# Layer 1 expert gathers: new homes for four of the eight gather slots, and the waits in front of them

A Trainium2 kernel in raw Bass, reviewed for correctness before it was run.

## The reference

~~~python
import numpy as np
import jax
import jax.numpy as jnp
def _softmax(x, axis=-1):
    return jax.nn.softmax(x, axis=axis)
def _gelu(x):
    return jax.nn.gelu(x, approximate=True)
def _silu(x):
    return jax.nn.silu(x)
def _sigmoid(x):
    return jax.nn.sigmoid(x)
def _layernorm(x, axis=-1, eps=1e-05):
    m = jnp.mean(x, axis=axis, keepdims=True)
    v = jnp.var(x, axis=axis, keepdims=True)
    return (x - m) / jnp.sqrt(v + eps)
def _scatter_add(tgt, idx, src, axis=0):
    return tgt.at[idx].add(src)
def _segment_sum(src, seg, n):
    return jax.ops.segment_sum(src, seg, n)
kernel_name = 'mk_recurrent_d2_jaxref_r8_f7e1cc'
def setup_inputs(seed: int=0):
    np.random.seed(seed)
    _w = jnp.asarray
    def _L0_attn_setup():
        import jax, jax.numpy as jnp
        import numpy as np
        D_MODEL = 256
        N_HEADS = 16
        HEAD_DIM = D_MODEL // N_HEADS
        BATCH = 2
        SEQ = 256
        def apply_rope(x):
            b, h, t, d = x.shape
            half = d // 2
            pos = jnp.arange(t, dtype=x.dtype)[:, None]
            inv_freq = 1.0 / 10000.0 ** (jnp.arange(half, dtype=x.dtype) / half)
            angles = pos * inv_freq[None, :]
            sin = jnp.sin(angles)[None, None]
            cos = jnp.cos(angles)[None, None]
            x1, x2 = (x[..., :half], x[..., half:])
            return jnp.concatenate([x1 * cos - x2 * sin, x1 * sin + x2 * cos], axis=-1)
        key = jax.random.key(seed)
        ks = jax.random.split(key, 5)
        scale = 1.0 / np.sqrt(D_MODEL)
        x = jax.random.normal(ks[0], (BATCH, SEQ, D_MODEL), dtype=jnp.float32)
        Wq = jax.random.normal(ks[1], (D_MODEL, D_MODEL), dtype=jnp.float32) * scale
        Wk = jax.random.normal(ks[2], (D_MODEL, D_MODEL), dtype=jnp.float32) * scale
        Wv = jax.random.normal(ks[3], (D_MODEL, D_MODEL), dtype=jnp.float32) * scale
        Wo = jax.random.normal(ks[4], (D_MODEL, D_MODEL), dtype=jnp.float32) * scale
        return {'x': x, 'Wq': Wq, 'Wk': Wk, 'Wv': Wv, 'Wo': Wo}
    _L0_attn_in = _L0_attn_setup()
    def _L0_ffn_setup():
        import jax, jax.numpy as jnp
        import numpy as np
        ALPHA = 1.702
        LIMIT = 7.0
        TOP_K = 4
        B, S, H = (1, 128, 256)
        E, D = (16, 256)
        key = jax.random.key(seed)
        ks = jax.random.split(key, 7)
        s = 0.02
        return {'hidden_states': jax.random.normal(ks[0], (B, S, H), dtype=jnp.float32), 'router_weight': jax.random.normal(ks[1], (E, H), dtype=jnp.float32) * s, 'router_bias': jax.random.normal(ks[2], (E,), dtype=jnp.float32) * s, 'gate_up_proj': jax.random.normal(ks[3], (E, H, 2 * D), dtype=jnp.float32) * s, 'gate_up_proj_bias': jax.random.normal(ks[4], (E, 2 * D), dtype=jnp.float32) * s, 'down_proj': jax.random.normal(ks[5], (E, D, H), dtype=jnp.float32) * s, 'down_proj_bias': jax.random.normal(ks[6], (E, H), dtype=jnp.float32) * s}
    _L0_ffn_in = _L0_ffn_setup()
    def _L1_attn_setup():
        import jax, jax.numpy as jnp
        import numpy as np
        B, N, E = (4, 512, 256)
        H_DIM = 256
        HEADS = 16
        DH = H_DIM // HEADS
        LN_EPS = 1e-05
        def _heads(t):
            b, n, _ = t.shape
            return t.reshape(b, n, HEADS, DH).transpose(0, 2, 1, 3)
        def _layernorm(x, g, b):
            mu = jnp.mean(x, axis=-1, keepdims=True)
            var = jnp.mean(jnp.square(x - mu), axis=-1, keepdims=True)
            return (x - mu) * jax.lax.rsqrt(var + LN_EPS) * g + b
        key = jax.random.key(seed)
        ks = jax.random.split(key, 10)
        s = 1.0 / np.sqrt(E)
        so = 1.0 / np.sqrt(H_DIM)
        return {'x': jax.random.normal(ks[0], (B, N, E), jnp.float32), 'Wqk': jax.random.normal(ks[1], (E, H_DIM), jnp.float32) * s, 'bqk': jnp.zeros((H_DIM,), jnp.float32), 'Wv': jax.random.normal(ks[2], (E, H_DIM), jnp.float32) * s, 'bv': jnp.zeros((H_DIM,), jnp.float32), 'Wu': jax.random.normal(ks[3], (E, H_DIM), jnp.float32) * s, 'bu': jnp.zeros((H_DIM,), jnp.float32), 'Wo': jax.random.normal(ks[4], (H_DIM, E), jnp.float32) * so, 'bo': jnp.zeros((E,), jnp.float32), 'ln_g': jnp.ones((H_DIM,), jnp.float32), 'ln_b': jnp.zeros((H_DIM,), jnp.float32)}
    _L1_attn_in = _L1_attn_setup()
    def _L1_ffn_setup():
        import jax, jax.numpy as jnp
        import numpy as np
        B, S, H = (1, 128, 256)
        E = 32
        K = 4
        I = 96
        SI = 512
        WSCALE = 0.02
        key = jax.random.key(seed)
        ks = jax.random.split(key, 8)
        inp = {'hidden_states': jax.random.normal(ks[0], (B, S, H), jnp.float32), 'router_w': jax.random.normal(ks[1], (H, E), jnp.float32) * WSCALE, 'w_gate': jax.random.normal(ks[2], (E, H, I), jnp.float32) * WSCALE, 'w_up': jax.random.normal(ks[3], (E, H, I), jnp.float32) * WSCALE, 'w_down': jax.random.normal(ks[4], (E, I, H), jnp.float32) * WSCALE, 'ws_gate': jax.random.normal(ks[5], (H, SI), jnp.float32) * WSCALE, 'ws_up': jax.random.normal(ks[6], (H, SI), jnp.float32) * WSCALE, 'ws_down': jax.random.normal(ks[7], (SI, H), jnp.float32) * WSCALE}
        return inp
    _L1_ffn_in = _L1_ffn_setup()
    _d = {'L0_attn_x': _L0_attn_in['x'], 'L0_attn_Wq': _L0_attn_in['Wq'], 'L0_attn_Wk': _L0_attn_in['Wk'], 'L0_attn_Wv': _L0_attn_in['Wv'], 'L0_attn_Wo': _L0_attn_in['Wo'], 'L0_ffn_router_weight': _L0_ffn_in['router_weight'], 'L0_ffn_router_bias': _L0_ffn_in['router_bias'], 'L0_ffn_gate_up_proj': _L0_ffn_in['gate_up_proj'], 'L0_ffn_gate_up_proj_bias': _L0_ffn_in['gate_up_proj_bias'], 'L0_ffn_down_proj': _L0_ffn_in['down_proj'], 'L0_ffn_down_proj_bias': _L0_ffn_in['down_proj_bias'], 'L1_attn_Wqk': _L1_attn_in['Wqk'], 'L1_attn_bqk': _L1_attn_in['bqk'], 'L1_attn_Wv': _L1_attn_in['Wv'], 'L1_attn_bv': _L1_attn_in['bv'], 'L1_attn_Wu': _L1_attn_in['Wu'], 'L1_attn_bu': _L1_attn_in['bu'], 'L1_attn_Wo': _L1_attn_in['Wo'], 'L1_attn_bo': _L1_attn_in['bo'], 'L1_attn_ln_g': _L1_attn_in['ln_g'], 'L1_attn_ln_b': _L1_attn_in['ln_b'], 'L1_ffn_router_w': _L1_ffn_in['router_w'], 'L1_ffn_w_gate': _L1_ffn_in['w_gate'], 'L1_ffn_w_up': _L1_ffn_in['w_up'], 'L1_ffn_w_down': _L1_ffn_in['w_down'], 'L1_ffn_ws_gate': _L1_ffn_in['ws_gate'], 'L1_ffn_ws_up': _L1_ffn_in['ws_up'], 'L1_ffn_ws_down': _L1_ffn_in['ws_down']}
    _x0 = _d['L0_attn_x']
    _d['L0_attn_x'] = jax.random.normal(jax.random.fold_in(jax.random.key(seed), 1), (4, 256, 256), dtype=_x0.dtype)
    del _x0
    return _d
def reference(L0_attn_x, L0_attn_Wq, L0_attn_Wk, L0_attn_Wv, L0_attn_Wo, L0_ffn_router_weight, L0_ffn_router_bias, L0_ffn_gate_up_proj, L0_ffn_gate_up_proj_bias, L0_ffn_down_proj, L0_ffn_down_proj_bias, L1_attn_Wqk, L1_attn_bqk, L1_attn_Wv, L1_attn_bv, L1_attn_Wu, L1_attn_bu, L1_attn_Wo, L1_attn_bo, L1_attn_ln_g, L1_attn_ln_b, L1_ffn_router_w, L1_ffn_w_gate, L1_ffn_w_up, L1_ffn_w_down, L1_ffn_ws_gate, L1_ffn_ws_up, L1_ffn_ws_down):
    def _L0_attn_ref(x, Wq, Wk, Wv, Wo):
        import jax, jax.numpy as jnp
        import numpy as np
        D_MODEL = 256
        N_HEADS = 16
        HEAD_DIM = D_MODEL // N_HEADS
        BATCH = 2
        SEQ = 256
        def apply_rope(x):
            b, h, t, d = x.shape
            half = d // 2
            pos = jnp.arange(t, dtype=x.dtype)[:, None]
            inv_freq = 1.0 / 10000.0 ** (jnp.arange(half, dtype=x.dtype) / half)
            angles = pos * inv_freq[None, :]
            sin = jnp.sin(angles)[None, None]
            cos = jnp.cos(angles)[None, None]
            x1, x2 = (x[..., :half], x[..., half:])
            return jnp.concatenate([x1 * cos - x2 * sin, x1 * sin + x2 * cos], axis=-1)
        b, t, _ = x.shape
        def proj(W):
            y = jnp.einsum('btd,ed->bte', x, W)
            return y.reshape(b, t, N_HEADS, HEAD_DIM).transpose(0, 2, 1, 3)
        q = apply_rope(proj(Wq))
        k = apply_rope(proj(Wk))
        v = proj(Wv)
        scores = jnp.einsum('bhqd,bhkd->bhqk', q, k) / np.sqrt(HEAD_DIM)
        causal = jnp.tril(jnp.ones((t, t), dtype=bool))
        scores = jnp.where(causal[None, None], scores, -jnp.inf)
        attn = jax.nn.softmax(scores, axis=-1)
        out = jnp.einsum('bhqk,bhkd->bhqd', attn, v)
        out = out.transpose(0, 2, 1, 3).reshape(b, t, D_MODEL)
        return jnp.einsum('btd,ed->bte', out, Wo)
    def _L0_ffn_ref(hidden_states, router_weight, router_bias, gate_up_proj, gate_up_proj_bias, down_proj, down_proj_bias):
        import jax, jax.numpy as jnp
        import numpy as np
        ALPHA = 1.702
        LIMIT = 7.0
        TOP_K = 4
        B, S, H = (1, 128, 256)
        E, D = (16, 256)
        batch, seq, hdim = hidden_states.shape
        x = hidden_states.reshape(-1, hdim)
        T = x.shape[0]
        logits = x @ router_weight.T + router_bias
        top_val, top_idx = jax.lax.top_k(logits, TOP_K)
        top_val = jax.nn.softmax(top_val, axis=-1)
        router_scores = jnp.zeros_like(logits).at[jnp.arange(T)[:, None], top_idx].set(top_val)
        gate_up = jnp.einsum('th,ehd->etd', x, gate_up_proj) + gate_up_proj_bias[:, None, :]
        gate = gate_up[..., ::2]
        up = gate_up[..., 1::2]
        gate = jnp.minimum(gate, LIMIT)
        up = jnp.clip(up, -LIMIT, LIMIT)
        glu = gate * jax.nn.sigmoid(gate * ALPHA)
        out = jnp.einsum('etd,edh->eth', (up + 1.0) * glu, down_proj) + down_proj_bias[:, None, :]
        out = out * router_scores.T[:, :, None]
        out = out.sum(axis=0)
        return out.reshape(batch, seq, hdim)
    def _L1_attn_ref(x, Wqk, bqk, Wv, bv, Wu, bu, Wo, bo, ln_g, ln_b):
        import jax, jax.numpy as jnp
        import numpy as np
        B, N, E = (4, 512, 256)
        H_DIM = 256
        HEADS = 16
        DH = H_DIM // HEADS
        LN_EPS = 1e-05
        def _heads(t):
            b, n, _ = t.shape
            return t.reshape(b, n, HEADS, DH).transpose(0, 2, 1, 3)
        def _layernorm(x, g, b):
            mu = jnp.mean(x, axis=-1, keepdims=True)
            var = jnp.mean(jnp.square(x - mu), axis=-1, keepdims=True)
            return (x - mu) * jax.lax.rsqrt(var + LN_EPS) * g + b
        q = x @ Wqk + bqk
        k = x @ Wqk + bqk
        v = jax.nn.silu(x @ Wv + bv)
        u = jax.nn.silu(x @ Wu + bu)
        q = jax.nn.elu(_heads(q))
        kh = jax.nn.elu(_heads(k))
        vh = _heads(v)
        kv = jnp.einsum('bhnd,bhne->bhde', kh, vh)
        out = jnp.einsum('bhnd,bhde->bhne', q, kv)
        out = out.transpose(0, 2, 1, 3).reshape(x.shape[0], x.shape[1], H_DIM)
        out = _layernorm(out, ln_g, ln_b)
        out = u * out
        return out @ Wo + bo
    def _L1_ffn_ref(hidden_states, router_w, w_gate, w_up, w_down, ws_gate, ws_up, ws_down):
        import jax, jax.numpy as jnp
        import numpy as np
        B, S, H = (1, 128, 256)
        E = 32
        K = 4
        I = 96
        SI = 512
        WSCALE = 0.02
        b, s, h = hidden_states.shape
        x = hidden_states.reshape(-1, h)
        T = x.shape[0]
        shared = jax.nn.silu(x @ ws_gate) * (x @ ws_up) @ ws_down
        logits = x @ router_w
        probs = jax.nn.softmax(logits.astype(jnp.float32), axis=-1)
        topw, topi = jax.lax.top_k(probs, K)
        topw = topw / jnp.sum(topw, axis=-1, keepdims=True)
        topw = topw.astype(hidden_states.dtype)
        combine = jnp.zeros((T, E), hidden_states.dtype).at[jnp.arange(T)[:, None], topi].add(topw)
        g = jnp.einsum('th,ehi->eti', x, w_gate)
        u = jnp.einsum('th,ehi->eti', x, w_up)
        hmid = jax.nn.silu(g) * u
        routed = jnp.einsum('eti,te,eih->th', hmid, combine, w_down)
        return (shared + routed).reshape(b, s, h)
    x = L0_attn_x
    xn = _layernorm(x, axis=-1)
    s = _L0_attn_ref(xn, L0_attn_Wq, L0_attn_Wk, L0_attn_Wv, L0_attn_Wo)
    g = _silu(_L0_ffn_ref(xn, L0_ffn_router_weight, L0_ffn_router_bias, L0_ffn_gate_up_proj, L0_ffn_gate_up_proj_bias, L0_ffn_down_proj, L0_ffn_down_proj_bias))
    x = x + s * g
    xn = _layernorm(x, axis=-1)
    s = _L1_attn_ref(xn, L1_attn_Wqk, L1_attn_bqk, L1_attn_Wv, L1_attn_bv, L1_attn_Wu, L1_attn_bu, L1_attn_Wo, L1_attn_bo, L1_attn_ln_g, L1_attn_ln_b)
    g = _silu(_L1_ffn_ref(xn, L1_ffn_router_w, L1_ffn_w_gate, L1_ffn_w_up, L1_ffn_w_down, L1_ffn_ws_gate, L1_ffn_ws_up, L1_ffn_ws_down))
    x = x + s * g
    return x
_drawn_inputs = setup_inputs
def setup_inputs(seed=0):
    import zlib
    import numpy as np
    out = dict(_drawn_inputs(seed))
    spreads = {'L1_attn_bqk': (0.0, 0.8),
     'L1_attn_bv': (0.0, 0.8),
     'L1_attn_bu': (0.0, 0.8),
     'L1_attn_bo': (0.0, 0.8),
     'L1_attn_ln_g': (1.0, 0.6),
     'L1_attn_ln_b': (0.0, 0.8)}
    factors = {'L0_attn_Wq': 8.0,
     'L0_attn_Wk': 8.0,
     'L0_attn_Wv': 8.0,
     'L0_attn_Wo': 8.0,
     'L0_ffn_router_weight': 8.0,
     'L0_ffn_router_bias': 8.0,
     'L0_ffn_gate_up_proj': 8.0,
     'L0_ffn_gate_up_proj_bias': 8.0,
     'L0_ffn_down_proj': 8.0,
     'L0_ffn_down_proj_bias': 8.0,
     'L1_attn_Wqk': 7.711,
     'L1_attn_Wv': 8.0,
     'L1_attn_Wu': 7.894,
     'L1_attn_Wo': 7.315,
     'L1_ffn_router_w': 8.0,
     'L1_ffn_w_gate': 8.0,
     'L1_ffn_w_up': 8.0,
     'L1_ffn_w_down': 8.0,
     'L1_ffn_ws_gate': 7.484,
     'L1_ffn_ws_up': 7.381,
     'L1_ffn_ws_down': 7.391}
    for name, (base, spread) in spreads.items():
        noise = np.random.default_rng([zlib.crc32(name.encode()), seed]).standard_normal(out[name].shape)
        drawn = base * np.exp(spread * noise) if base else spread * noise
        out[name] = jnp.asarray(drawn.astype(out[name].dtype))
    for name, factor in factors.items():
        out[name] = (out[name] * factor).astype(out[name].dtype)
    return out
~~~

## The kernel before

This version passed the check below.

Parts that the change does not touch are left out, as marked.

~~~python
import concourse.bass as bass
from concourse import mybir
from contextlib import ExitStack
P = 128
D = 256
KD = D // P
TOK = 1024
NTT = TOK // P
TOPK = 4
HEADS, DH = 16, 16
BATCH, SEQ = 4, 256
HALF = 8
MASKED = 1.0e30
E0, F0 = 16, 256
E1, F1 = 32, 96
SH = 512
LIMIT, ALPHA = 7.0, 1.702
EPS = 1e-5
PARTS = 2.0 ** 15
HALF_ROWS = P // 2
def tiles_needed(experts, rows):
    parts = (TOK * TOPK + experts * (rows - 1)) // rows
    return -(-parts * rows // P)
NT0, NT1 = tiles_needed(E0, P), tiles_needed(E1, HALF_ROWS)
C_ID, C_IOTA, C_TOK, C_MASK, C_TRI, C_BD, C_PMOD, C_PART, C_HALF, C_END = (0, 128, 256, 264, 520, 648, 776, 777, 778, 779)
C_COS, C_SIN, C_ALL = C_END, C_END + 2 * SEQ, C_END + 4 * SEQ
def constants():
# ... lines 28 to 32 left out
    c[:, C_TOK:C_TOK + NTT] = p + 1 + P * np.arange(NTT)[None, :]
    c[:, C_MASK + P:C_MASK + 2 * P] = np.where(f > p, MASKED, 0.0)
    c[:, C_TRI:C_TRI + P] = p < f
    c[:, C_BD:C_BD + P] = p // DH == f // DH
# ... lines 37 to 44 left out
    c[:, C_PART:C_PART + 1] = np.where((p >= 32) & (p < 96), -1.0, 0.0)
    return c
def build_program(nc, x, consts, wqkv0, wo0, wr0, rb0, gub0, dnb0, gu0, dn0,
                  wqvu1, b768, wo1, lnrow, bo1, wr1, gu1, dn1, wsgu, wsdn, out):
    f32, bf16, fp16, i32, u32 = mybir.dt.float32, mybir.dt.bfloat16, mybir.dt.float16, mybir.dt.int32, mybir.dt.uint32
    ALU, ACT, AX = mybir.AluOpType, mybir.ActivationFunctionType, mybir.AxisListType
    ctx = ExitStack()
    with ctx:
        def sb(name, shape, dt=f32):
            return ctx.enter_context(nc.sbuf_tensor(name, shape, dt))
        def sem(name):
            return ctx.enter_context(nc.semaphore(name))
        xn_dram = [nc.dram_tensor(f"xn_rows{n}", (TOK, D), f32, kind="Internal").ap() for n in (0, 1)]
        ys_dram = [nc.dram_tensor(f"sorted_rows{n}", (nt * P, D), f32, kind="Internal").ap()
                   for n, nt in ((0, NT0), (1, NT1))]
        cst = sb("cst", [P, C_END])
        ident = cst[:, C_ID:C_ID + P]
        iota = cst[:, C_IOTA:C_IOTA + P]
        tokid = cst[:, C_TOK:C_TOK + NTT]
        bdiag = cst[:, C_BD:C_BD + P]
        pmod = cst[:, C_PMOD:C_PMOD + 1]
        part = cst[:, C_PART:C_PART + 1]
        halfid = cst[:, C_HALF:C_HALF + 1]
        maskz = cst[:, C_MASK:C_MASK + 2 * P]
        tri_bf = sb("tri_bf", [P, P], bf16)
        ones_bf = sb("ones_bf", [P, P], bf16)
        iota_m = sb("iota_mid", [P, P, 2], fp16)
        iota_t = sb("iota_tiles", [P, P // 2, 2], fp16)
        ones_e = sb("ones_e", [P, E1])
        big = sb("experts", [P, E0 * KD * 2 * F0 + E0 * KD * D])
        GU0 = E0 * KD * 2 * F0
        GU1 = E1 * KD * 2 * F1
        dn0_sb = big[:, GU0:]
        gw = big[:, 0:4 * KD * 2 * F0].rearrange("p (s n) -> p s n", s=4)
        gu1_sb, dn1_sb = big[:, 0:GU1], big[0:F1, GU0:]
        wsgu_sb = big[:, GU1:GU1 + KD * 2 * SH].rearrange("p (k n) -> p k n", k=KD)
        off = GU1 + KD * 2 * SH
        wsdn_sb = big[:, off:off + 4 * D].rearrange("p (k n) -> p k n", k=4)
        off += 4 * D
        wo1_sb = big[:, off:off + KD * D].rearrange("p (k n) -> p k n", k=KD)
        off += KD * D
        lng_sb, bo1_sb = big[:, off:off + D], big[:, off + D:off + 2 * D]
        assert off + 2 * D <= GU0
        wqkv_sb = sb("wqkv", [P, KD, 3 * D + E1])
        wo0_sb = sb("wo0", [P, KD, D])
        b768_sb = sb("b768", [P, 3 * D])
        lnb_sb = sb("lnb", [P, D])
        rb0_sb = sb("rb0", [P, E0])
        bias_bf = sb("bias_bf", [P, 2 * F0 + D], bf16)
        gub_bf, dnb_bf = bias_bf[0:96, 0:2 * F0], bias_bf[:, 2 * F0:]
        xr = sb("xr", [P, NTT, D])
        xn = sb("xn", [P, NTT, D])
        att = sb("att", [P, 8192])
        til = sb("til", [P, 5120])
        qkT = att[:, 0:4096].rearrange("p (a f w t) -> p a f w t", a=2, f=2, w=2)
        vst = att[:, 0:4096].rearrange("p (t h d) -> p t h d", t=NTT, h=HEADS)
        rope_cs = big[:, 14336:14336 + 4 * SEQ].rearrange("p (c w t) -> p c w t", c=2, w=2)
        wqk_halves = big[:, 12288:12288 + KD * 2 * D].rearrange("p (k w f n) -> p k w f n", k=KD, w=2, f=2)
        heads_qk = [big[:, at:at + 4096].rearrange("p (w q t) -> p w q t", w=2, q=4) for at in (4096, 8192)]
        v_rows = att[:, 4096:6144].rearrange("p (t n) -> p t n", t=NTT)
        xnT0 = att[:, 6144:8192].rearrange("p (k t) -> p k t", k=KD)
        q1r, v1r, u1r = (att[:, 2048 * n:2048 * (n + 1)].rearrange("p (t n) -> p t n", t=NTT)
                         for n in range(3))
        kvb = til[:, 0:512].rearrange("p (s g n) -> p s g n", s=2, g=2)
        xnT1 = att[:, 6144:8192].rearrange("p (k t) -> p k t", k=KD)
        rows1 = att[:, 0:6144].rearrange("p (w t n) -> p w t n", w=3, t=NTT)
        q1T = xn[:, :, :].rearrange("p t n -> p (t n)").rearrange("p (g t) -> p g t", g=2)
        xg = til[:, 0:1024].rearrange("p (s n) -> p s n", s=4)
        xgT = til[:, 1024:1536].rearrange("p (s k t) -> p s k t", s=2, k=KD)
        gbuf = til[:, 1536:2048].rearrange("p (s n) -> p s n", s=2)
        ubuf = til[:, 2048:2560].rearrange("p (s n) -> p s n", s=2)
        sig = til[:, 2560:3072].rearrange("p (s n) -> p s n", s=2)
        hT = til[:, 3584:4096].rearrange("p (s k t) -> p s k t", s=2, k=KD)
        ybuf = til[:, 4096:5120].rearrange("p (s n) -> p s n", s=4)
        xgT1 = til[:, 1024:2048].rearrange("p (s c k t) -> p s c k t", s=2, c=2, k=KD)
        rows_h = til[:, 2048:2560].rearrange("p (s c n) -> p s c n", s=2, c=2)
        sig1 = til[:, 2560:3072].rearrange("p (s c n) -> p s c n", s=2, c=2)
        hT1 = til[0:F1, 3584:4096].rearrange("p (s c t) -> p s c t", s=2, c=2)
        xn_free = xn[:, :, :].rearrange("p t n -> p (t n)")
        gu_second = [xn_free[:, n * 384:(n + 1) * 384] for n in range(4)]
        wqkv_free = wqkv_sb[:, :, :].rearrange("p k n -> p (k n)")
        xg1 = [xg[:, n, :] for n in range(4)] + [wqkv_free[:, n * D:(n + 1) * D] for n in range(4)]
        dn_second = [wo0_sb[0:F1, n, :] for n in range(2)] + [xn_free[0:F1, 1536 + n * D:1536 + (n + 1) * D] for n in range(2)]
        pr = [til[:, 384 * n:384 * (n + 1)] for n in range(6)]
        prT = [til[:, 384 * n:384 * (n + 1)] for n in range(6, 9)] + [big[:, 14336 + 384 * n:14336 + 384 * (n + 1)] for n in range(5)]
        otb = til[:, 3584:4096]
        shg = big[:, 6144:10240].rearrange("p (h m t) -> p h m t", h=2, m=4)
        shs = til[:, 2048:3072].rearrange("p (s t) -> p s t", s=2)
        a1T = til[:, 3072:3584].rearrange("p (s k t) -> p s k t", s=2, k=KD)
        fbuf = til[:, 3584:4096].rearrange("p (s n) -> p s n", s=2)
        fsig = til[:, 512:1536].rearrange("p (s n) -> p s n", s=4)
        rou = sb("rou", [P, 3584])
        ohs = [a.bitcast(bf16) for a in (big[:, 15360:15616], rou[:, 0:512])]
        sl4 = rou[:, 512:1536]
        amat = rou[:, 1536:3584].bitcast(fp16).rearrange("p (i h n j) -> p i h n j", i=NTT, h=2, j=2)
        bmat = til[:, 2048:3072].bitcast(fp16).rearrange("p (i h n j) -> p i h n j", i=NTT, h=2, j=2)
        eqt = til[:, 3072:4096].bitcast(fp16).rearrange("p (i h n j) -> p i h n j", i=NTT, h=2, j=2)
        fsum = rou[:, 0:2048].rearrange("p (t n) -> p t n", t=NTT)
        fsum2 = big[:, 12288:14336].rearrange("p (t n) -> p t n", t=NTT)
        fours = [(rou, big)[n // 2][:, n % 2 * 1024:(n % 2 + 1) * 1024].rearrange("p (k n) -> p k n", k=TOPK) for n in range(4)]
        ftanh, fsil, oTs = (rou[:, at:at + 512].rearrange("p (t n) -> p t n", t=2) for at in (2048, 2560, 3072))
        rtmp = rou[:, 3072:3584].rearrange("p (f w t) -> p f w t", f=2, w=2)
        bias_f = big[:, 4096:4864]
        wt_parts = big[:, 15616:16128].bitcast(bf16).rearrange("p (t g u e) -> p t g u e", t=NTT, g=4, u=2)
        ident_bf = big[:, 16128:16192].bitcast(bf16)
        wt_turned = rou[:, 0:512].bitcast(bf16)
        wt_prod = rou[:, 512:1024].rearrange("p (t k e) -> p t k e", t=NTT, k=TOPK)
        wt_full, wt_rest = (rou[:, at:at + P].rearrange("p (t e) -> p t e", t=NTT) for at in (1024, 1152))
        f1r = big[:, 10240:12288].rearrange("p (t n) -> p t n", t=NTT)
        a1r = big[:, 2048:4096].rearrange("p (t n) -> p t n", t=NTT)
        qexp = big[:, 4096:6144].rearrange("p (t n) -> p t n", t=NTT)
        bnst = sb("bnst", [P, NTT, 6])
        mv = sb("mv", [P, NTT, 2])
        sd = sb("sd", [P, NTT])
        rstd = sb("rstd", [P, NTT])
        lgt = sb("lgt", [P, NTT * E1])
        top = sb("top", [P, NTT, 8])
        topi = sb("topi", [P, NTT, 8], u32)
        ohalf = sb("oh_halves", [P, 4 * E1], bf16)
        wraw = sb("wraw", [P, NTT, TOPK])
        wsum = sb("wsum", [P, NTT])
        wtop = sb("wtop", [P, NTT, TOPK])
        mcnt = sb("mcnt", [P, NTT * E1], bf16)
        nts = sb("nts", [P, E1])
        enda = sb("enda", [P, E1])
        base = sb("base", [P, E1])
        slotf = sb("slotf", [P, NTT * TOPK])
        slotu = [sb(f"slotu{n}", [P, NTT * TOPK], u32) for n in (0, 1)]
        tile0 = sb("tile_base", [P, NTT * TOPK])
        gidx = sb("gidx", [P, NT1], u32)
        texcol = sb("texcol", [P, 1])
        nmr = sb("nmr", [P, NTT])
        texi = sb("texi", [P, P], i32)
        selc = sb("selc", [96, NT0], bf16)
        bcol = sb("bcol", [P, 4, NT0])
        wq = sb("wq", [P, NTT, 2, 3, 2], fp16)
        slot16 = sb("slot_mid", [P, NTT, 2, 2], fp16)
        tile16 = sb("slot_tile", [P, NTT, 2, 2], fp16)
        wtile = sb("wtile", [P, NT1])
        stk = sb("stk", [P, 2, 2, SEQ])
        ost = stk[:, 0, :, 0:P]
        wbs = [a.bitcast(fp16)
               for a in [rou[:, 384 * n:384 * (n + 1)] for n in range(4)] + [til[:, 4096:4480], til[:, 4480:4864]]
               + [stk[:, n, :, :].rearrange("p w t -> p (w t)")[:, 0:384] for n in range(2)]]
        shift1 = (rou[:, 2048:3072].rearrange("p (t n) -> p t n", t=4), stk.rearrange("p a w t -> p (a w) t"))
        mxs = sb("mxs", [P, 6, 2])
        ahead = sb("tables_ahead", [P, 1])
        rec = sb("rec", [P, 2, HALF])
        ps = ctx.enter_context(nc.psum_tensor("ps", [P, 8, 512], f32))
        psf = ps[:, :, :].rearrange("p b n -> p (b n)")
        s_x = [sem(f"x_in{h}") for h in range(2)]
        s_cst, s_wr, s_bias, s_wqkv, s_dn0, s_w1, s_wqvu1, s_small1, s_tab1 = map(sem, (
            "cst_in", "wr_in", "bias_in", "wqkv_in", "down0_in", "experts1_in", "wqvu1_in",
            "small1_in", "tables1_in"))
        s_rb = sem("router_bias_in")
        s_rows = sem("row_shifts_gains")
        s_id = sem("identity_in")
        s_cbf = sem("casts_done")
        s_tab = sem("iota_tables")
        s_bsp = sem("bias_split_done")
        s_pool = sem("pool_chain")
        s_dve = sem("dve_chain")
        s_out = sem("out_stored")
        class Layer:
            def __init__(self, n):
                self.n, self.E, self.F, self.NT = n, (E0, E1)[n], (F0, F1)[n], (NT0, NT1)[n]
                self.KF, self.FP = -(-self.F // P), min(self.F, P)
                self.xnT = (xnT0, xnT1)[n]
                self.ve_ready = sem(f"variances{n}")
                self.sd_ready = sem(f"deviations{n}")
                self.xn_ready = sem(f"xn_ready{n}")
                self.xn_stored = sem(f"xn_stored{n}")
                self.xT_done = sem(f"xnT_done{n}")
                self.xnT_ready = sem(f"xnT_ready{n}")
                self.rt_done = sem(f"logits_projected{n}")
                self.nar_done = sem(f"narrow_projected{n}")
                self.lg_read = sem(f"logits_read{n}")
                self.nar_read = sem(f"narrow_read{n}")
                self.wide_done = sem(f"wide_projected{n}")
                self.wide_read = sem(f"wide_read{n}")
                self.wexp_out = sem(f"top_exps{n}")
                self.m_ready = sem(f"choices{n}")
                self.rank_done = sem(f"ranks_done{n}")
# ... lines 228 to 257 left out
        L = [Layer(0), Layer(1)]
        (s_rope, s_vst, s_sc, s_mx, s_exp, s_pT, s_pTr, s_pTa, s_pv, s_otr, s_oa, s_rec, s_on,
         s_oT, s_oTr, s_wo, s_s, s_fe, s_sil) = map(sem, (
            "rope_done", "v_columns_ready", "scores_done", "min_ready", "probs_ready", "probsT_done", "probsT_ready", "probsT_ready_act", "half_attended",
            "attn_copied", "attn_turned_back", "recip_ready", "attn_ready", "attnT_done", "attnT_ready",
# ... lines 263 to 295 left out
        def run_pairs(stages):
            run_steps(BATCH * HEADS // 2, BATCH * HEADS // 2, stages)
        def logits_bank(s, p):
            return (2, 3, 4, 4)[p] if s.n else (2, 3, 6, 7)[p]
# ... lines 300 to 303 left out
        MIXED = (("up", 0), ("up", 1), ("keys", 0), ("up", 2), ("keys", 1), ("queries", 0), ("up", 3), ("keys", 2),
# ... lines 305 to 310 left out
        EARLY_ROWS = ((0, 4), (4, 6), (6, 8))
        ONCE = BATCH * HEADS // 2
        block = ctx.enter_context(nc.Block())
        @block.sync
        def _(sp):
            x_rows = x.rearrange("(t p) d -> p t d", p=P)
            sp.dma_start(xr[:, 0:4, :], x_rows[:, 0:4, :]).then_inc(s_x[0], 16)
            sp.dma_start(cst[:, 0:P], consts[:, 0:P]).then_inc(s_id, 16)
            sp.dma_start(xr[:, 4:8, :], x_rows[:, 4:8, :]).then_inc(s_x[1], 16)
            sp.dma_start(wqkv_sb[:, :, 3 * D:3 * D + E0], wr0).then_inc(s_wr, 16)
            sp.dma_start(cst[:, P:], consts[:, P:C_END]).then_inc(s_cst, 16)
            sp.dma_start(rb0_sb[:, :], rb0.partition_broadcast(P)).then_inc(s_rb, 16)
            sp.dma_start(wqkv_sb[:, :, 0:3 * D], wqkv0).then_inc(s_wqkv, 16)
            sp.wait_ge(s_pool, 1)
            for j in range(3):
# ... lines 326 to 344 left out
                if t % 4 == 0:
                    sp.load(now, texi[0:1, t:t + 4])
                e = sp.snap(now[t % 4], min_val=0, max_val=E0 - 1)
                if t >= 4:
                    sp.wait_ge(L[0].gu_done, t - 3)
                sp.dma_start(gw[:, t % 4, :], gu0[:, bass.ds(e, 1), :].rearrange("p o n -> p (o n)")).then_inc(L[0].w_full[t % 4], 16)
            def store_tiles(s):
                rows = ys_dram[s.n].rearrange("(t p) d -> t p d", p=P)
                def store(t, j):
                    sp.wait_ge(s.y_ready, t + 1)
                    sp.dma_start(rows[t], ybuf[:, j, :]).then_inc(s.y_stored[j], 16)
                def place_heads(half, k):
                    if k == 0:
                        sp.wait_ge(s_rope, NTT // 2 * (half + 1))
                    for n in (3 * k, 3 * k + 1):
                        place_head(sp, half, n)
                for t in range(s.NT + 2):
                    if s.n == 0 and t + 4 < s.NT:
                        tile_weight(t + 4)
                    if s.n == 0 and (16 <= t < 27 or 28 <= t < 39):
                        place_heads(t // 28, t - (16, 28)[t // 28])
                    if t >= 2:
                        store(t - 2, (t - 2) % 4)
            tile_weights(4)
            sp.wait_ge(s_bsp, 1)
            sp.dma_start(dnb_bf[96 + E0:P, :], dnb_bf[32:32 + E0, :]).then_inc(s_bias, 16)
            sp.wait_ge(L[0].gu_done, 1)
            sp.dma_start(wo0_sb[:, :, :], wo0).then_inc(s_small1, 16)
            sp.dma_start(b768_sb[:, :], b768.partition_broadcast(P)).then_inc(s_small1, 16)
            sp.dma_start(lnb_sb[:, :], lnrow[1:2, :].partition_broadcast(P)).then_inc(s_small1, 16)
            sp.wait_ge(L[0].wide_done, NTT)
            sp.dma_start(wqkv_sb[:, :, 0:3 * D], wqvu1).then_inc(s_wqvu1, 16)
            sp.dma_start(wqkv_sb[:, :, 3 * D:], wr1).then_inc(s_wqvu1, 16)
            store_tiles(L[0])
            sp.wait_ge(L[0].y_done, NT0)
            def gate_up_columns(c):
                e = slice(c * 4, c * 4 + 4)
                sp.dma_start(gu1_sb.rearrange("p (e n) -> p e n", e=E1)[:, e, :], gu1[:, e, :]).then_inc(s_w1, 16)
            def down_rows(c):
                e = slice(c * 4, c * 4 + 4)
                sp.dma_start(dn1_sb.rearrange("p (e n) -> p e n", e=E1)[:, e, :], dn1[:, e, :]).then_inc(s_w1, 16)
            for n, gate_ups, downs in ((1, (0,), (0,)), (3, (1,), (1,)), (5, (), (2, 3)), (7, (), (4, 5)), (9, (2,), (6,)), (11, (3,), (7,)), (13, (4,), ())):
                sp.wait_ge(s_pv, n)
                for c in gate_ups:
                    gate_up_columns(c)
                for c in downs:
                    down_rows(c)
            sp.wait_ge(s_sc, BATCH * HEADS)
            for c in (5, 6, 7):
                gate_up_columns(c)
            sp.wait_ge(s_sum, BATCH)
            sp.wait_ge(s_pv, 4 * BATCH)
            sp.dma_start(wsgu_sb, wsgu).then_inc(s_tab1, 16)
            sp.dma_start(wsdn_sb, wsdn).then_inc(s_tab1, 16)
            sp.dma_start(wo1_sb, wo1).then_inc(s_tab1, 16)
            sp.dma_start(lng_sb, lnrow[0:1, :].partition_broadcast(P)).then_inc(s_tab1, 16)
            sp.dma_start(bo1_sb, bo1.partition_broadcast(P)).then_inc(s_tab1, 16)
            store_xn(L[1])
            store_tiles(L[1])
            for i in range(NTT):
                sp.wait_ge(L[1].g_done, i + 1)
                sp.dma_start(out[i * P:(i + 1) * P, :], xr[:, i, :]).then_inc(s_out, 16)
            sp.wait_ge(s_out, 16 * NTT)
        @block.gpsimd
        def _(po):
            chain = [0]
            def link(ins):
                chain[0] += 1
                ins.then_inc(s_pool, 1)
                po.wait_ge(s_pool, chain[0])
            def gather_tiles(s):
                ge(po, s.xn_stored, 16 * NTT)
                po.wait_ge(s.lists, 1)
                def gather(t):
                    if s.n == 0:
                        if t >= 4:
                            po.wait_ge(s.xgT_done, t - 3)
                        to, full = xg[:, t % 4, :], s.xg_full[t % 4]
                    else:
                        if t == 4:
                            po.wait_ge(s.wide_done, NTT)
                        if t >= 8:
                            po.wait_ge(s.xgT_done, t - 7)
                        to, full = xg1[t % 8], s.xg_full[t // 2 % 4]
                    po.indirect_dma_start(to, None, xn_dram[s.n],
                                          bass.IndirectOffsetOnAxis(ap=gidx[:, t:t + 1], axis=0))\
                      .then_inc(full, 16)
                for t in range(4):
                    gather(t)
                for t in range(4, s.NT):
                    gather(t)
                    if s.n == 0 and t == 7:
                        po.wait_ge(s.lists, 3)
                        po.wait_ge(s.wide_read, NTT)
                        po.wait_ge(s_dn0, 80)
                    if s.n == 0 and t >= 7 and (t - 7) % 3 == 0 and (t - 7) // 3 < NTT:
                        rotate((t - 7) // 3)
                    if s.n == 0 and t in (33, 44):
                        a = t // 44
                        po.wait_ge(s_heads[a], 16 * 32)
                        po.memset(vst[:, 4 * a:4 * a + 4, :, DH:DH + 1], 1.0).then_inc(s_vst, 1)
                        po.memset(vst[:, 4 * a:4 * a + 4, :, DH + 1:], 0.0).then_inc(s_vst, 1)
            def rotate(i):
                at = slice(i % 2 * P, (i % 2 + 1) * P)
                ct, st = (rope_cs[:, c, :, at].unsqueeze(1).broadcast_to([P, 2, 2, P]) for c in range(2))
                raw = qkT[:, i // 4, :, :, i % 4 * P:(i % 4 + 1) * P]
                po.tensor_tensor(rtmp, raw, st, ALU.mult).then_inc(s_rst, 1)
                po.wait_ge(s_rst, 2 * i + 1)
                po.tensor_tensor(raw, raw, ct, ALU.mult).then_inc(s_rst, 1)
                po.wait_ge(s_rst, 2 * i + 2)
                po.tensor_tensor(raw[:, 0, :, :], raw[:, 0, :, :], rtmp[:, 1, :, :], ALU.subtract)
                po.tensor_tensor(raw[:, 1, :, :], raw[:, 1, :, :], rtmp[:, 0, :, :], ALU.add).then_inc(s_rope, 1)
                po.wait_ge(s_rope, i + 1)
            def gather_four(i):
                ge(po, s_f1, i - 3)
                po.wait_ge(s_four[i % 4], 64 * (2 + i // 4))
                for k in range(TOPK):
                    po.indirect_dma_start(fours[i % 4][:, k, :], None, ys_dram[1],
                                          bass.IndirectOffsetOnAxis(ap=slotu[1][:, i * TOPK + k:i * TOPK + k + 1], axis=0))\
                      .then_inc(s_four[i % 4], 16)
            def gather_back(s):
                po.wait_ge(s.wexp_out, 2 + BATCH)
                for b in range(BATCH):
                    for r in range(2):
                        for half, rows in ((0, fsum), (1, fsum2)):
                            for i in (2 * b, 2 * b + 1):
                                k = 2 * r + half
                                ge(po, s_four[i % 2 * 2 + half], 32 * b + 16 * r)
                                po.indirect_dma_start(rows[:, i, :], None, ys_dram[s.n],
                                                      bass.IndirectOffsetOnAxis(ap=slotu[s.n][:, i * TOPK + k:i * TOPK + k + 1], axis=0),
                                                      compute_op=ALU.add if r or half else ALU.bypass).then_inc(s_four[i % 2 * 2 + half], 16)
            def tiles_stored(s):
                for j in range(4):
                    po.wait_ge(s.y_stored[j], 16 * ((s.NT - j + 3) // 4))
            link(po.memset(bias_f[:, :], 0.0))
            po.wait_ge(s_cst, 16)
            po.tensor_scalar(iota_m[:, :, :], iota.unsqueeze(2).broadcast_to([P, P, 2]), -63.5, None, ALU.add).then_inc(s_tab, 1)
            po.tensor_scalar(iota_t[:, :, :], iota[:, 0:P // 2].unsqueeze(2).broadcast_to([P, P // 2, 2]), float(P), None, ALU.mult).then_inc(s_tab, 1)
            po.wait_ge(s_wqkv, 16)
            for w in range(2):
                link(po.tensor_copy(wqk_halves[:, :, w, :, :].rearrange("p k f (h d) -> p k f h d", d=HALF),
                                    wqkv_sb[:, :, w * D:(w + 1) * D].rearrange("p k (h f d) -> p k f h d", f=2, d=HALF)))
            gather_tiles(L[0])
            tiles_stored(L[0])
            gather_back(L[0])
            link(po.memset(nmr[:, :], -0.5))
            for n, (t0, t1) in enumerate(EARLY_ROWS):
                po.wait_ge(L[1].ve_ready, n + 1)
                po.tensor_tensor(rstd[:, t0:t1], sd[:, t0:t1], nmr[:, t0:t1], ALU.pow).then_inc(L[1].sd_ready, 1)
            gather_tiles(L[1])
            tiles_stored(L[1])
            for i in range(NTT):
                gather_four(i)
        @block.scalar
        def _(ac):
            second_owner = [ac.alloc_register(f"second_owner{j}") for j in range(4)]
            ac.wait_ge(s_dve, 1)
            ac.activation(rstd[:, 0:1], ones_e[:, 0:1], ACT.Sqrt)
            def turned(s, i):
                ac.wait_ge(s.xT_done, i + 1)
                ac.activation(s.xnT[:, :, i * P:(i + 1) * P],
# ... lines 506 to 510 left out
            def wide(s, i):
                ac.wait_ge(s.wide_done, i + 1)
                if s.n == 0:
                    ac.activation(qkT[:, i // 4, i % 4 // 2, i % 2, :], ps[:, 4 + i % 4, :], ACT.Copy).then_inc(s.wide_read, 1)
# ... lines 515 to 558 left out
            def tiles(s):
# ... lines 560 to 581 left out
                def copy_down(p):
                    t = 2 * p + 1
                    if p == 0:
                        ac.wait_ge(s_w1, 256)
                        ac.wait_ge(s.lists, 2)
                        ac.wait_ge(s_wo, BATCH)
                    if p == 1:
                        ac.wait_ge(s.xT_done, NTT)
# ... lines 590 to 662 left out
            def probs(half):
                def work(p, j):
                    h = 2 * p + half
                    ac.wait_ge(s_mx, h * 2 + 2)
                    for tt, cols in ((0, slice(0, P)), (1, slice(P, 3 * P))):
                        ins = ac.activation(pr[h % len(pr)][:, cols], pr[h % len(pr)][:, cols], ACT.Exp,
# ... lines 669 to 687 left out
            def turned_rows(*tiles):
                return lambda n, j: [turned(L[1], i) for i in tiles]
            run_pairs([(13, 8, lambda b, j: gate_tanh(b, j) if b < BATCH - 1 else None), (1, 1, probs(1)), (2, 1, probs_turned_act),
                       (8, 4, turned0), (0, 1, probs(0)), (4, 2, attended),
                       (33, ONCE, turned_rows(0, 1)), (34, ONCE, turned_rows(2, 3)), (34, ONCE, lambda n, j: gate_tanh(BATCH - 1, j)),
                       (37, ONCE, turned_rows(4, 5))])
            turn_and_project(L[1])
            tiles(L[1])
            ac.wait_ge(s_z, 3 * NTT)
            for b in range(BATCH):
                ac.activation(qexp[:, 2 * b:2 * b + 2, :], q1r[:, 2 * b:2 * b + 2, :], ACT.Exp).then_inc(s_qe, 1)
            def shared(n):
# ... lines 700 to 734 left out
        def _(pe):
# ... lines 736 to 744 left out
            def router(s, i):
# ... lines 746 to 750 left out
                for k in range(KD):
                    mm = pe.matmul(ps[:, logits_bank(s, i // 2), i % 2 * s.E:(i % 2 + 1) * s.E], s.xnT[:, k, i * P:(i + 1) * P],
                                   wqkv_sb[:, k, 3 * D:3 * D + s.E], start=(k == 0), stop=(k == KD - 1))
                if i % 2 == 1:
                    mm.then_inc(s.rt_done, 1)
            def narrow(s, i):
# ... lines 757 to 759 left out
                for k in range(KD):
                    mm = pe.matmul(ps[:, narrow_bank(s, i), 0:D], s.xnT[:, k, i * P:(i + 1) * P],
                                   wqkv_sb[:, k, 2 * D:3 * D], start=(k == 0), stop=(k == KD - 1))
                mm.then_inc(s.nar_done, 1)
            def wide(s, i, parts=range(KD)):
                if i == 0 and s.n == 0:
                    pe.wait_ge(s_pool, 3)
                if s.n == 1 and i < 4:
                    pe.wait_ge((s.lg_read, s.nar_read, s.nar_read, s_s)[i], (4, 7, 8, BATCH)[i])
                elif i < 4:
                    pe.wait_ge((s.nar_read, s.nar_read, s.lg_read, s.lg_read)[i], (7, 8, 3, 4)[i])
                else:
                    pe.wait_ge(s.wide_read, i - 3)
                for k in parts:
# ... lines 774 to 776 left out
                    else:
                        mm = pe.matmul(ps[:, 4 + i % 4, :], s.xnT[:, k, i * P:(i + 1) * P], wqkv_sb[:, k, 0:2 * D],
                                       start=(k == 0), stop=(k == KD - 1))
                if KD - 1 in parts:
                    mm.then_inc(s.wide_done, 1)
            def count(s, p):
                pe.wait_ge(s.m_ready, p + 1)
# ... lines 784 to 875 left out
            def tiles(s):
# ... lines 877 to 890 left out
                def turn_two(p):
# ... lines 892 to 894 left out
                    for c in range(2):
                        t = 2 * p + c
                        for k in range(KD):
                            mm = pe.transpose(ps[:, p % 2, c * D + k * P:c * D + (k + 1) * P], xg1[t % 8][:, k * P:(k + 1) * P], ident)
                        mm.then_inc(s.xgT_done, 1)
                def up_two(p):
# ... lines 901 to 940 left out
                def turn(t, j):
# ... lines 942 to 944 left out
                    for k in range(KD):
                        mm = pe.transpose(ps[:, j % 2, k * P:(k + 1) * P], xg[:, j, k * P:(k + 1) * P], ident)
                    mm.then_inc(s.xgT_done, 1)
                def up(t, j):
# ... lines 949 to 1036 left out
            def scores(n, j):
# ... lines 1038 to 1043 left out
                if n >= 1:
                    pe.wait_ge(s_mx, 8 * n)
                at = n // 4 % 2 * SEQ
                for tt, cols in ((0, slice(0, P)), (1, slice(P, 3 * P))):
# ... lines 1048 to 1101 left out
            def project0(tt):
                def work(b, j):
# ... lines 1104 to 1108 left out
                    if tt == 1:
                        mm.then_inc(s_wo, 1)
                return work
            def rows_ahead(turns, routers):
                def work(n, j):
                    if 0 in turns:
                        pe.wait_ge(s_mx, 4 * BATCH * HEADS // 2)
                    for i in turns:
                        turn(L[1], i)
# ... lines 1118 to 1199 left out
        def _(ve):
# ... lines 1201 to 1221 left out
            def picks(s, p):
                E = s.E
# ... lines 1224 to 1254 left out
            def route(s):
                E, NT = s.E, s.NT
# ... lines 1257 to 1309 left out
            def bias_parts():
                ve.wait_ge(s_bias, 160)
                with nc.allow_low_precision("the biases in three parts of bf16, exact to fp32"):
                    link(ve.tensor_copy(bias_bf[:, :], bias_f[:, :]))
                    link(ve.scalar_tensor_tensor(out=bias_f[:, :], in0=bias_bf[:, :], scalar=part, in1=bias_f[:, :], op0=ALU.mult, op1=ALU.add))
                    link(ve.tensor_copy(bias_bf[:, :], bias_f[:, :]))
                    link(ve.tensor_tensor(bias_bf[64:96, :], bias_f[64:96, :], bias_bf[64:96, :], ALU.subtract))
                ve.engine_nop().then_inc(s_bsp, 1)
            def weight_parts():
# ... lines 1319 to 1341 left out
            def weights(s):
                NT = s.NT
# ... lines 1344 to 1357 left out
            def tiles(s):
                F = s.F
# ... lines 1360 to 1467 left out
            ve.wait_ge(s_cst, 16)
            ve.tensor_copy(tri_bf[:, :], cst[:, C_TRI:C_TRI + P]).then_inc(s_cbf, 1)
            route(L[0])
            tiles(L[0])
            def smallest(p, j):
                for h in (2 * p, 2 * p + 1):
# ... lines 1474 to 1476 left out
                    for tt, cols in ((0, slice(0, P)), (1, slice(P, 3 * P))):
                        ve.tensor_tensor_reduce(out=pr[h % len(pr)][:, cols], in0=ps[:, h % 4, cols], in1=maskz[:, (1 - tt) * P:2 * P],
                                                scale=1.0, scalar=3.0e38, op0=ALU.add, op1=ALU.min,
                                                accum_out=mxs[:, h % len(pr), tt:tt + 1]).then_inc(s_mx, 1)
            def probs_turned(p, j):
                ve.wait_ge(s_pT, 2 * p + 1)
# ... lines 1483 to 1500 left out
            def residual(b, j):
                ve.wait_ge(s_sil, b + 1)
                ve.wait_ge(s_wo, b + 1)
                ve.scalar_tensor_tensor(out=fsil, in0=fsil, scalar=0.5, in1=ps[:, 7, :].rearrange("p (t n) -> p t n", t=2),
                                        op0=ALU.mult, op1=ALU.mult).then_inc(s_s, 1)
# ... lines 1506 to 1527 left out
            def first(work):
                return lambda b, j: work(b, j) if b < BATCH - 1 else None
            run_pairs([(0, 1, smallest), (2, 1, probs_turned), (13, 8, first(gate0)), (17, 8, row_stats), (13, 8, residual), (15, 8, add_residual),
                       (7, 4, scale_rows), (12, 8, first(row_sums)),
                       (30, ONCE, lambda n, j: row_moments(0)), (32, ONCE, lambda n, j: rows_ahead(0)),
                       (33, ONCE, lambda n, j: row_moments(1)), (33, ONCE, lambda n, j: row_sums(BATCH - 1, j)),
                       (35, ONCE, lambda n, j: rows_ahead(1)),
                       (36, ONCE, lambda n, j: choices(L[1], 0)), (36, ONCE, lambda n, j: gate0(BATCH - 1, j))])
            row_moments(2)
            picks(L[1], 1)
# ... lines 1538 to 1556 left out
            for what, n in MIXED:
# ... lines 1558 to 1569 left out
                else:
                    ve.wait_ge(s_a1, n + 1)
                    for tt in range(2):
                        ins = ve.bn_stats(bnst[:, 2 * n + tt, :], a1r[:, 2 * n + tt, :])
                    if n == BATCH - 1:
                        link(ins)
            for i in range(NTT):
# ... lines 1577 to 1624 left out
def kernel(**inputs):
# ... lines 1626 to 1661 left out
    args = [nc.dram_tensor("in_" + k, v.shape, mybir.dt.from_np(v.dtype), kind="ExternalInput").ap() for k, v in arrays.items()]
    args.append(nc.dram_tensor("out", (TOK, D), mybir.dt.float32, kind="ExternalOutput").ap())
    build_program(nc, *args)
    r = run_bass_kernel_spmd(nc, [{"in_" + k: v for k, v in arrays.items()}], core_ids=[0])
    return r.results[0]["out"].reshape(BATCH, SEQ, D)
~~~

## The change

The layer 1 expert phase gathers token rows into eight slots, and four of them used to lie in the projection weights `wqkv_sb`, so gathers 4 to 7 could not start until every wide projection had finished. The change moves those four slots to memory meant to be idle by then: two in the tail of `rou`, one over the causal mask in `cst`, one over the gate/up bias parts in `bias_bf`. The wait on `wide_done` becomes waits on `s_wo` and `s_mx`, the last readers of the attention buffer and of the mask. Gathers 4 to 7 can then run under the layer 1 projections, and the tile loop starts with more rows at hand.

~~~diff
--- before.py
+++ after.py
@@ -121,10 +121,9 @@
         sig1 = til[:, 2560:3072].rearrange("p (s c n) -> p s c n", s=2, c=2)
         hT1 = til[0:F1, 3584:4096].rearrange("p (s c t) -> p s c t", s=2, c=2)
         xn_free = xn[:, :, :].rearrange("p t n -> p (t n)")
         gu_second = [xn_free[:, n * 384:(n + 1) * 384] for n in range(4)]
-        wqkv_free = wqkv_sb[:, :, :].rearrange("p k n -> p (k n)")
-        xg1 = [xg[:, n, :] for n in range(4)] + [wqkv_free[:, n * D:(n + 1) * D] for n in range(4)]
+        xg1 = [xg[:, n, :] for n in range(4)]
         dn_second = [wo0_sb[0:F1, n, :] for n in range(2)] + [xn_free[0:F1, 1536 + n * D:1536 + (n + 1) * D] for n in range(2)]
         pr = [til[:, 384 * n:384 * (n + 1)] for n in range(6)]
         prT = [til[:, 384 * n:384 * (n + 1)] for n in range(6, 9)] + [big[:, 14336 + 384 * n:14336 + 384 * (n + 1)] for n in range(5)]
         otb = til[:, 3584:4096]
@@ -143,8 +142,9 @@
         fsum2 = big[:, 12288:14336].rearrange("p (t n) -> p t n", t=NTT)
         fours = [(rou, big)[n // 2][:, n % 2 * 1024:(n % 2 + 1) * 1024].rearrange("p (k n) -> p k n", k=TOPK) for n in range(4)]
         ftanh, fsil, oTs = (rou[:, at:at + 512].rearrange("p (t n) -> p t n", t=2) for at in (2048, 2560, 3072))
         rtmp = rou[:, 3072:3584].rearrange("p (f w t) -> p f w t", f=2, w=2)
+        xg1 += [rou[:, 3072:3328], rou[:, 3328:3584], cst[:, C_MASK:C_MASK + D], bias_bf.bitcast(f32)[:, 0:D]]
         bias_f = big[:, 4096:4864]
         wt_parts = big[:, 15616:16128].bitcast(bf16).rearrange("p (t g u e) -> p t g u e", t=NTT, g=4, u=2)
         ident_bf = big[:, 16128:16192].bitcast(bf16)
         wt_turned = rou[:, 0:512].bitcast(bf16)
@@ -421,9 +421,10 @@
                             po.wait_ge(s.xgT_done, t - 3)
                         to, full = xg[:, t % 4, :], s.xg_full[t % 4]
                     else:
                         if t == 4:
-                            po.wait_ge(s.wide_done, NTT)
+                            po.wait_ge(s_wo, BATCH)
+                            po.wait_ge(s_mx, 2 * BATCH * HEADS)
                         if t >= 8:
                             po.wait_ge(s.xgT_done, t - 7)
                         to, full = xg1[t % 8], s.xg_full[t // 2 % 4]
                     po.indirect_dma_start(to, None, xn_dram[s.n],
~~~

## The check

The check is the build for the chip, then a run in the instruction-level simulator with its race detector on. The run must end, and the outputs must be finite and agree with the reference within bounds. The ways it can end:

A. it passes
B. a data race: two accesses to the same memory (SBUF, PSUM or DRAM) that nothing orders, a PSUM bank conflict among them
C. a semaphore race: a wait that different increments can meet, or an increment or clear that is not ordered with a wait and can change what the wait sees
D. deadlock or hang: instructions wait on each other for ever, whether the build finds the cycle, the simulator stops, or the run times out
E. NaN or inf turns up in an output or on the way
F. wrong values: finite, but they differ from the reference by more than the check allows
G. a read of memory that was never written or still holds another tile's data, or an access out of bounds
H. the build refuses the kernel: no space, an operand or instruction that the hardware rules do not allow, or a check of the builder such as low-precision accumulation
I. the chip stops the program with an error

## The review, before the run

**`rou[:, 3072:3584]`, slots 4 and 5.** Three other views cover these columns.
- `rtmp` is layer 0 rope scratch, used only by Pool, which ends each `rotate` with `po.wait_ge(s_rope, i + 1)`, before it issues the layer 1 gathers.
- `oTs` is read by the output projection. `po.wait_ge(s_wo, BATCH)` covers that.
- `amat = rou[:, 1536:3584]` holds 256 fp32 columns per token tile. Token tile 6 is 3072:3328 and tile 7 is 3328:3584, exactly the two new slots. Layer 1 routing fills `amat` again, after `oTs` is dead, so `s_wo` says nothing about it.

The only remaining guard for `amat` is `po.wait_ge(s.lists, 1)` at the top of `gather_tiles`. That count must cover the `gidx` that the gathers read. The question is whether PE has finished with `amat` by then.

The visible layouts suggest two uses. `eqt` and `bmat` have the same shape (8 x 2 x 64 x 2), as a tile one-hot and its token-weighted form would. `wbs` has eight buffers of 768 fp16, which is 2 x 64 x 2 x 3, matching the three entries per choice in `wq`. So a token product `amat` x `bmat` would give `gidx`, and a later product `amat` x `wbs` would give `wtile`. There is a separate `weights(s)` function.

Layer 0 supports this. Before `rotate` writes `rtmp`, in the same columns, Pool executes `po.wait_ge(s.lists, 3)` although it already holds count 1. Nothing else `rotate` writes needs that wait: `qkT` is covered by `wide_read`, and the tables by `s_dn0`. Count 3 therefore looks like the point where `amat` is free.

The layer 1 path has no such wait. After count 1, gathers 0 to 3 issue, the two new waits pass at once, and gathers 4 and 5 write `amat` tiles 6 and 7. The weight matmuls may still have to read them. The old wait on `wide_done` did not matter here, because the old slots were in `wqkv_sb`. The Trainium skill's DMA page leaves ordering to semaphore waits, and none is visible on this pair. The list code is left out, so a single product before count 1 would make it safe.

**`cst[:, C_MASK:C_MASK + D]`, slot 6.** This is columns 264:520, exactly `maskz`, and stops at `C_TRI`. `smallest` increments `s_mx` twice per head for 64 heads, 128 in all. The wait is `2 * BATCH * HEADS` = 128. Safe.

**`bias_bf.bitcast(f32)[:, 0:D]`, slot 7.** 768 bf16 are 384 fp32, so 256 fit, covering bf16 0:512, the columns of `gub_bf`. Its last layer 0 readers are PE matmuls that come before the last `s_wo`, and matmuls complete in order. The late SP copy touches only `dnb_bf`, columns 512 on. Safe. The call is on the tensor handle, not on an access pattern. `stk.rearrange` shows that handles take view methods, so a refusal is a small risk.

**Deadlock.** All `s_wo` and `s_mx` increments belong to layer 0 attention, which layer 1 routing already needs. Neither can depend on gathers 4 to 7. Safe.

**Slot reuse and counts.** `xg1` still has eight entries, appended before any engine uses them. `t >= 8` waits `xgT_done >= t - 7`. `xg_full[t // 2 % 4]` still takes 32 per pair, and a pair four later starts only after the earlier pair's first tile was turned. Unchanged and safe.

**Shapes and numerics.** Every slot is [128, 256] fp32, as before. No arithmetic changes.

**Other layer 1 users of the tail.** `fours` and `fsum` end at 2048 and `shift1` at 3072. Safe.

Least trust: gathers 4 and 5 against the layer 1 reads of `amat`, behind only `lists` 1.

A 31, B 56, C 1, D 2, E 1, F 3, G 1, H 4, I 1.

Forecast: B.

## The result

The version failed with a data race.

~~~text
RaceCondition: Single-core race (core 0)
READ(rou) without proper synchronization with prior op WRITE(rou) that updates gathered1_2 to 16, but this READ only waited on gathered1_2 >= 0. The prior op is SDMA packets on SWDGE queue 0 (qPoolDynamic) engines 0,1,2,3,4,5,6,7,8,9,10,11,12,13,14,15 (#83 on engine 0).
Prior Instruction I-1188 :  PL DMACopy out=[dt.float32@rou_set+3072:[[3584, 128], [1, 256]]] in=[dt.float32@xn_rows1_set:[[256, 1024], [1, 256]], dt.uint32@gidx_set+4:[[48, 128], [1, 1]], R[Pool_last_index_1186]] queue=qPoolDynamic mode=Copy oob_is_err=True cce_op=AluOpType.bypass single_packet=False ant_dge_precooked=False  update:S[gathered1_2]+=16
Current Instruction I-6081 :  PE Matmult wait:S[onehots_ready1]>=16 out=[dt.float32@ps_set+3840:[[4096, 128], [1, 144]]] in=[dt.float16@stk_set:[[2048, 128], [2, 144]], dt.float16@rou_set+6144:[[7168, 128], [2, 128]]] start_tensor_calc=False stop_tensor_calc=False tile_size=(128, 128) tile_position=(0, 0) 
~~~

## The repair

A later version passed the same check. Against the failing version:

~~~diff
--- before.py
+++ after.py
@@ -137,34 +137,35 @@
         sl4 = rou[:, 512:1536]
         amat = rou[:, 1536:3584].bitcast(fp16).rearrange("p (i h n j) -> p i h n j", i=NTT, h=2, j=2)
         bmat = til[:, 2048:3072].bitcast(fp16).rearrange("p (i h n j) -> p i h n j", i=NTT, h=2, j=2)
         eqt = til[:, 3072:4096].bitcast(fp16).rearrange("p (i h n j) -> p i h n j", i=NTT, h=2, j=2)
         fsum = rou[:, 0:2048].rearrange("p (t n) -> p t n", t=NTT)
         fsum2 = big[:, 12288:14336].rearrange("p (t n) -> p t n", t=NTT)
         fours = [(rou, big)[n // 2][:, n % 2 * 1024:(n % 2 + 1) * 1024].rearrange("p (k n) -> p k n", k=TOPK) for n in range(4)]
         ftanh, fsil, oTs = (rou[:, at:at + 512].rearrange("p (t n) -> p t n", t=2) for at in (2048, 2560, 3072))
         rtmp = rou[:, 3072:3584].rearrange("p (f w t) -> p f w t", f=2, w=2)
-        xg1 += [rou[:, 3072:3328], rou[:, 3328:3584], cst[:, C_MASK:C_MASK + D], bias_bf.bitcast(f32)[:, 0:D]]
         bias_f = big[:, 4096:4864]
         wt_parts = big[:, 15616:16128].bitcast(bf16).rearrange("p (t g u e) -> p t g u e", t=NTT, g=4, u=2)
         ident_bf = big[:, 16128:16192].bitcast(bf16)
         wt_turned = rou[:, 0:512].bitcast(bf16)
         wt_prod = rou[:, 512:1024].rearrange("p (t k e) -> p t k e", t=NTT, k=TOPK)
         wt_full, wt_rest = (rou[:, at:at + P].rearrange("p (t e) -> p t e", t=NTT) for at in (1024, 1152))
         f1r = big[:, 10240:12288].rearrange("p (t n) -> p t n", t=NTT)
         a1r = big[:, 2048:4096].rearrange("p (t n) -> p t n", t=NTT)
         qexp = big[:, 4096:6144].rearrange("p (t n) -> p t n", t=NTT)
+        xg_more = sb("xg_more", [P, D])
         bnst = sb("bnst", [P, NTT, 6])
         mv = sb("mv", [P, NTT, 2])
         sd = sb("sd", [P, NTT])
         rstd = sb("rstd", [P, NTT])
         lgt = sb("lgt", [P, NTT * E1])
         top = sb("top", [P, NTT, 8])
+        xg1 += [cst[:, C_MASK:C_MASK + D], bias_bf.bitcast(f32)[:, 0:D], lgt[:, :], xg_more[:, :]]
         topi = sb("topi", [P, NTT, 8], u32)
         ohalf = sb("oh_halves", [P, 4 * E1], bf16)
         wraw = sb("wraw", [P, NTT, TOPK])
         wsum = sb("wsum", [P, NTT])
         wtop = sb("wtop", [P, NTT, TOPK])
         mcnt = sb("mcnt", [P, NTT * E1], bf16)
         nts = sb("nts", [P, E1])
         enda = sb("enda", [P, E1])
         base = sb("base", [P, E1])
~~~

## Which parts matter

Each of these was run through the same check:

- only the part of the repair at lines 146 to 146 (from `xg1 += [rou[:, 3072:3328], rou[:, 3328:3584], cst[:, C_MASK:C_MASK + D`) of the failing version: was refused by the build ("IndexError: list index out of range /   line 407, in build_program: @block.gpsimd /   line 494, in _: gather_tiles(L[1])")
- only the part of the repair at lines 156 to 156 (from `bnst = sb("bnst", [P, NTT, 6])`) of the failing version: failed with a data race, as before
- the repair without its part at lines 146 to 146 (from `xg1 += [rou[:, 3072:3328], rou[:, 3328:3584], cst[:, C_MASK:C_MASK + D`) of the failing version: failed with a data race, as before
- the repair without its part at lines 162 to 162 (from `topi = sb("topi", [P, NTT, 8], u32)`) of the failing version: was refused by the build ("IndexError: list index out of range /   line 408, in build_program: @block.gpsimd /   line 495, in _: gather_tiles(L[1])")

## Why

**The fault.** The change adds `xg1 += [rou[:, 3072:3328], rou[:, 3328:3584], ...]`, so gathers 4 and 5 write into `rou`. Those columns are also the last two token tiles of `amat = rou[:, 1536:3584].bitcast(fp16)`.

`amat` has 2048 fp32 columns over `NTT` = 8 tiles, which is 256 per tile. Tile 6 starts at 1536 + 6 x 256 = 3072.

**The writer in the message.** I-1188 takes its indices at `gidx_set+4`, which is column 4, so t = 4. It writes 256 fp32 from `rou_set+3072`, which is `xg1[4]`. Its semaphore `gathered1_2` is `s.xg_full[t // 2 % 4]` with 4 // 2 % 4 = 2.

**The reader in the message.** I-6081 is a matmul with an fp16 operand at `rou_set+6144`. That is fp32 column 3072. It takes 128 elements at step 2, which is half 0 of `amat` tile 6. Its other operand starts at `stk_set` offset 0, which is entry 6 of `wbs`. It is 144 columns wide, 3 x `NT1` (48). Both operands therefore belong to token tile 6, and the start and stop flags, both false, fit the middle of an accumulation.

**The order of events.** In layer 1, Pool waits for `xn_stored` and `po.wait_ge(s.lists, 1)`, and issues gathers 0 to 3. At t = 4 it waits for `s_wo` and `s_mx`, which count layer 0 attention only. Gather 4 then writes over `amat` tile 6.

PE still has the product with the `wbs` operand to run. It waits for `onehots_ready1` and not for gather 4: the tool says it "only waited on gathered1_2 >= 0". Nothing on Pool before gather 4 waits for that product either. Since the read came after the gather, count 1 of `lists` does not stand for the end of this product.

Before the change, slots 4 to 7 lay in `wqkv_sb`, so no gather into an `xg1` slot touched `amat`.

**The repair.** The part that removes the fault is the deletion of the old `xg1 +=` line. With every other part applied and that line kept, the race stays. The eight slots are then still the old ones, and the four added later are never reached by `xg1[t % 8]`.

Deleting that line alone leaves four slots, and the build stops with an IndexError. The new line `xg1 += [cst[:, C_MASK:C_MASK + D], bias_bf.bitcast(f32)[:, 0:D], lgt[:, :], xg_more[:, :]]` is thus needed as the replacement. Without it the same IndexError appears.

`xg_more = sb("xg_more", [P, D])` only supplies memory for the last entry; alone it changes nothing. The repair without that line was not run.

This is a cure and not a silencing: no `xg1` slot shares bytes with `amat` any more. The waits on `s_wo` and `s_mx` are unchanged in the version that passed. The mask and bias slots also remain, two places earlier in the list. So neither was the cause.

**Not settled.** By the same arithmetic gather 5 would hit `amat` tile 7, but the check stopped at the first pair. What the product computes is in code left out. A wait for a later count of `s.lists` before gather 4, as layer 0 has before `rotate`, might also order the pair. That was not run, and its cost in lost overlap is not shown.

## On a chip

It could do harm on a chip too: Pool has no wait for the matmul before it issues the gather, and the skill's DMA page says that any semaphore wait for a DMA happens on the issuing sequencer before dispatch. If the rows land first, the matmul reads fp32 token bytes as fp16 entries of `amat` and the result is wrong. Whether the timing on a chip would bring that about is not shown.

## The review in hindsight

The review forecast B and named the right pair: gather 4 into `amat` tile 6, behind only count 1 of `lists`. Two steps decided it. The first was working out that tile 6 of `amat` is 3072:3328. The second was asking why layer 0 waits for `po.wait_ge(s.lists, 3)` before `rotate` writes the same columns when Pool already holds count 1.

The guess that `wbs` meets `amat` in a later product holds: the message shows `amat` tile 6 multiplied with an operand in `stk`, where entry 6 of `wbs` lies. That this product yields `wtile` remains unshown.

The places it called safe hold up as far as the runs go. The mask slot, the bias slot with its `bitcast`, and both new waits are all in the version that passed.

## What to carry to other kernels

When a buffer moves into memory borrowed from another one, list every view of those columns, including bitcast views of other widths, and find the last reader of each in the current phase. A wait that closes one tenant's use, here `s_wo` for `oTs`, says nothing about another tenant that refills the same bytes later. If another path through the same columns waits for a higher count of a semaphore, find out what that count protects before writing there with a lower one.
